# A change to a kernel

A Trainium2 kernel in Tile for eight cores. Each change is traced through the code before it is run; then its result is given, and at the end why.

## The inputs

From the reference program:

~~~python
kernel_name = 'mk_seq_postln_d1_jaxref_r4_9c2f24'
_drawn_inputs = setup_float32
def setup_float32(seed: int=0):
    np.random.seed(seed)
    _w = jnp.asarray
    def _L0_attn_setup():
        import jax, jax.numpy as jnp
        import numpy as np
        D_MODEL = 256
        NUM_HEADS = 16
        BATCH = 2
        SEQ = 512
        def _trunc_normal(key, shape, std):
            return jax.random.truncated_normal(key, -3.0, 3.0, shape, dtype=jnp.float32) * std
        key = jax.random.key(0)
        kx, kq, kk, kv, ko = jax.random.split(key, 5)
        std = (2.0 / (D_MODEL + D_MODEL)) ** 0.5
        return {'X': jax.random.normal(kx, (BATCH, SEQ, D_MODEL), dtype=jnp.float32), 'q_proj': _trunc_normal(kq, (D_MODEL, D_MODEL), std), 'k_proj': _trunc_normal(kk, (D_MODEL, D_MODEL), std), 'v_proj': _trunc_normal(kv, (D_MODEL, D_MODEL), std), 'o_proj': _trunc_normal(ko, (D_MODEL, D_MODEL), std)}
    _L0_attn_in = _L0_attn_setup()
    def _L0_ffn_setup():
        import jax, jax.numpy as jnp
        import numpy as np
        NUM_HEADS = 16
        TOP_K = 2
        key = jax.random.key(0)
        ks = jax.random.split(key, 5)
        B, S, D, E = (4, 512, 256, 8)
        scale = 0.02
        return {'x': jax.random.normal(ks[0], (B, S, D), dtype=jnp.float32), 'W_qkv': jax.random.normal(ks[1], (D, 3 * D), dtype=jnp.float32) * scale, 'b_qkv': jnp.zeros((3 * D,), dtype=jnp.float32), 'W_gate': jax.random.normal(ks[2], (D, E), dtype=jnp.float32) * scale, 'b_gate': jnp.zeros((E,), dtype=jnp.float32), 'W_experts': jax.random.normal(ks[3], (E, D, D), dtype=jnp.float32) * scale, 'b_experts': jnp.zeros((E, D), dtype=jnp.float32)}
    _L0_ffn_in = _L0_ffn_setup()
    _d = {'L0_attn_X': _L0_attn_in['X'], 'L0_attn_q_proj': _L0_attn_in['q_proj'], 'L0_attn_k_proj': _L0_attn_in['k_proj'], 'L0_attn_v_proj': _L0_attn_in['v_proj'], 'L0_attn_o_proj': _L0_attn_in['o_proj'], 'L0_ffn_W_qkv': _L0_ffn_in['W_qkv'], 'L0_ffn_b_qkv': _L0_ffn_in['b_qkv'], 'L0_ffn_W_gate': _L0_ffn_in['W_gate'], 'L0_ffn_b_gate': _L0_ffn_in['b_gate'], 'L0_ffn_W_experts': _L0_ffn_in['W_experts'], 'L0_ffn_b_experts': _L0_ffn_in['b_experts']}
    _x0 = _d['L0_attn_X']
    _d['L0_attn_X'] = jax.random.normal(jax.random.fold_in(jax.random.key(0), 1), (4, 2048, 256), dtype=_x0.dtype)
    del _x0
    return _d
def setup_float32(seed=0):
    import zlib
    import numpy as np
    out = dict(_drawn_inputs(seed))
    spreads = {'L0_ffn_b_qkv': (0.0, 0.1), 'L0_ffn_b_gate': (0.0, 0.1), 'L0_ffn_b_experts': (0.0, 0.33)}
    factors = {'L0_ffn_W_qkv': 4.558}
    for name, (base, spread) in spreads.items():
        noise = np.random.default_rng([zlib.crc32(name.encode()), seed]).standard_normal(out[name].shape)
        drawn = base * np.exp(spread * noise) if base else spread * noise
        out[name] = jnp.asarray(drawn.astype(out[name].dtype))
    for name, factor in factors.items():
        out[name] = (out[name] * factor).astype(out[name].dtype)
    return out
def setup_inputs():
    return {k: jnp.asarray(v).astype(jnp.bfloat16) for k, v in setup_float32(0).items()}
~~~

## The kernel

This version passes the check below. Parts that the changes do not touch are left out, as marked.

~~~python
import numpy as np
import concourse.bass as bass
from concourse import mybir
from concourse.kernels.custom_comms.subchip_allgather import tile_subchip_allgather
BF = mybir.dt.bfloat16
F32 = mybir.dt.float32
U32 = mybir.dt.uint32
AF = mybir.ActivationFunctionType
ALU = mybir.AluOpType
AX = mybir.AxisListType
PSUM = bass.MemoryType.PSUM
NPBF = mybir.dt.np(BF)
ROWSUM = 1e26
EPS = 1e-5
SCALE = 0.25
ONES2 = 0x3F803F80
LAG = 2
SLOT = 1815
WARM = 70
def input_shard_spec():
    return {}
class Lane:
    def __init__(self):
        self.q = []
    def add(self, cols, dve, name, fn, due=1e6, after=0.0):
        self.q.append((cols, dve, name, fn, due, after))
    def due(self):
        return min(x[4] - 0.75 * i for i, x in enumerate(self.q))
class Stream:
    def __init__(self, nc, ps, pp, lanes, done):
        self.nc, self.ps, self.pp, self.lanes, self.done = nc, ps, pp, lanes, done
        self.slot, self.pend, self.free, self.credit, self.early, self.now, self.cols = 0, [], 0.0, 0.0, {}, 0.0, 0
    def step(self, lane, at):
        cols, dve, name, fn, _, _ = lane.q.pop(0)
        fn()
        self.done.add(name)
        pe = cols * 0.52 + (70 if cols else 0) if self.slot < 70 else cols * 0.833 + (107 if cols else 0)
        self.credit -= pe
        self.cols += cols
        self.free = max(self.free, at) + pe + dve + 250
    def need(self, name):
        if name is None or name in self.done:
            return
        lane = next(l for l in self.lanes if any(x[2] == name for x in l.q))
        while name not in self.done:
            credit = self.credit
            self.step(lane, self.now)
            self.now += self.free - self.now
            self.credit = credit
    def bg(self, off):
        at = self.now + off
        if self.free > at + (450 if off < 1000 else 200) or self.credit < 250:
            return
        ready = [lane for lane in self.lanes if lane.q and lane.q[0][5] <= at]
        if ready:
            self.step(min(ready, key=Lane.due), at)
    def run(self, u):
        nc = self.nc
        for n in u["need"]:
            self.need(n)
        s = [self.ps.tile([128, 1024], F32, name="s", tag="s") for _ in range(2)]
        p = self.pp.tile([128, 2048], BF, name="p", tag="p")
        if self.slot < WARM:
            n = min(max(1150 - self.cols, 0 if self.slot in (1, 2, 3, 4) else 128), 1024)
            for i in range(0, n, 512):
                self.idle(s[0], i, min(n - i, 512))
            self.cols = 0
        u["qk"](s)
        w = u["width"]
        for i in range(2):
            if w == 512:
                nc.scalar.activation(p[:, i * 1024:(i + 1) * 1024], s[i][:], AF.Exp, scale=SCALE)
            else:
                nc.scalar.activation(p[:, i * 1024:(i + 1) * 1024].rearrange("p (b c) -> p b c", b=2)[:, :, 0:w],
                                     s[i][:].rearrange("p (b c) -> p b c", b=2)[:, :, 0:w], AF.Exp, scale=SCALE)
        u["mask"](p)
        part = u["width"] / 512
        self.credit = min(self.credit + part * (1150 if self.slot < 70 else 740), 1400)
        self.now += SLOT * part
        self.pend.append((self.slot, u, p))
        for i in range(2):
            if i:
                self.pv(self.slot - LAG)
            if (self.slot, i) in self.early:
                self.early[self.slot, i]()
                self.cols += 1200
            elif i == 0 or part == 1:
                self.bg((540, 1610)[i])
        self.slot += 1
    def pv(self, upto, force=False):
        closed = False
        while self.pend and self.pend[0][0] <= upto:
            _, u, p = self.pend[0]
            if u["first"] and closed and not force:
                break
            self.pend.pop(0)
            for n in u["vneed"]:
                self.need(n)
            u["pv"](p)
            if u["done"]:
                u["done"]()
                closed = True
    def finish(self):
        for l in self.lanes:
            while l.q:
                self.step(l, self.now)
        while self.pend:
            self.pv(self.slot, True)
def fallback(tc, ins, X, out, c_idf, c_row, c_qpos, c_iota):
    nc = tc.nc
    with (
        tc.tile_pool(name="fc", bufs=1) as cp,
        tc.tile_pool(name="fw", bufs=1) as wp,
        tc.tile_pool(name="fs", bufs=1, space=PSUM) as ps,
        tc.tile_pool(name="fm", bufs=2, space=PSUM) as pm,
    ):
        def const(shape, name, dt=F32):
            return cp.tile(shape, dt, name="f_" + name, tag="f_" + name)
        def work(shape, name, dt=F32):
            return wp.tile(shape, dt, name="f_" + name, tag="f_" + name)
        def bank():
            return pm.tile([128, 512], F32, name="f_m", tag="f_m")
        def load32(name, src, shape):
            b = work(shape, "lb", BF)
            nc.sync.dma_start(out=b[:], in_=src)
            t = const(shape, name)
            nc.vector.tensor_copy(t[:], b[:])
            return t
        def loadt(name, src):
            b = load32(name, src.rearrange("(r p) d -> p r d", p=128), [128, 2, 256])
            t = const([128, 2, 256], name + "_tr")
            m = bank()
            for r in range(2):
                for kt in range(2):
                    nc.tensor.transpose(m[:, (kt * 2 + r) * 128:(kt * 2 + r + 1) * 128],
                                        b[:, r, kt * 128:(kt + 1) * 128], idf[:])
            nc.vector.tensor_copy(t[:].rearrange("p k c -> p (k c)"), m[:])
            return t
# ... lines 139 to 155 left out
        wq, wk, wv, wo = [loadt(n, ins[f"L0_attn_{n}_proj"]) for n in "qkvo"]
# ... lines 157 to 164 left out
        xT = const([128, 2, 2048], "xT")
        V = const([128, 16, 256], "V")
        O = const([128, 16, 256], "O")
        qT = const([16, 2048], "qT")
        kT = const([16, 2048], "kT")
        def blk(t, j):
            return t[:, bass.ds(j, 1), :].rearrange("p o d -> p (o d)")
        def norm(y, dst):
            st, mv = work([128, 6], "st"), work([128, 2], "mv")
            nc.vector.bn_stats(st[:], y[:])
            nc.vector.bn_aggr(mv[:], st[:])
            rs, rr = work([128, 1], "rs"), work([128, 1], "rr")
            nc.vector.tensor_scalar(rs[:], mv[:, 1:2], EPS, None, ALU.add)
            nc.gpsimd.tensor_tensor(rr[:], rs[:], neg[:], ALU.pow)
            nc.vector.tensor_scalar(dst, y[:], mv[:, 0:1], rr[:], ALU.subtract, ALU.mult)
        def attention(qw, kw, vw, bias, causal):
# ... lines 181 to 196 left out
            with tc.For_i(0, 16) as h:
# ... lines 198 to 211 left out
                with tc.For_i(0, 16) as j:
                    qj = work([16, 128], "qj")
                    nc.vector.tensor_copy(qj[:], qT[:, bass.ds(j * 128, 128)])
                    s = ps.tile([128, 2048], F32, name="f_s", tag="f_s")
# ... lines 216 to 309 left out
def kernel(tc, ins, outs):
    nc = tc.nc
    X = ins["L0_attn_X"]
# ... lines 313 to 315 left out
    c_half = nc.inline_tensor(np.tile(np.array([[0.0, 1.0], [1.0, 0.0]])[:, None], (1, 128, 1)).astype(np.float32),
                              name="c_half")
    c_idf = nc.inline_tensor(ident.astype(np.float32), name="c_idf")
    c_row = nc.inline_tensor(np.arange(2048.0)[None].astype(np.float32), name="c_row")
    c_qpos = nc.inline_tensor((np.arange(128.0)[:, None] + 128 * np.arange(16.0)[None]).astype(np.float32),
                              name="c_qpos")
    c_first = nc.inline_tensor((np.arange(8.0) == 0)[:, None].astype(np.float32), name="c_first")
    c_iota = nc.inline_tensor(np.tile(np.arange(8.0), (128, 1)).astype(np.float32), name="c_iota")
    ag_in = [nc.dram_tensor(f"ag_in{i}", [128, 4096], BF) for i in range(2)]
    ag_out = [nc.dram_tensor(f"ag_out{i}", [2, 128, 4096], BF) for i in range(2)]
    urgent, floats, prep, misc, own, loads, fill = [Lane() for _ in range(7)]
    done = set()
    with (
        tc.tile_pool(name="c", bufs=1) as cp,
        tc.tile_pool(name="p", bufs=LAG + 2) as pp,
        tc.tile_pool(name="w", bufs=2) as wp,
        tc.tile_pool(name="s", bufs=3, space=PSUM) as ps,
        tc.tile_pool(name="a", bufs=1, space=PSUM) as pa,
        tc.tile_pool(name="m", bufs=1, space=PSUM) as pm,
        tc.manual_schedule(),
    ):
        stream = Stream(nc, ps, pp, [urgent, floats, prep, misc, own, loads, fill], done)
        def const(shape, dt, name, tag=None):
            return cp.tile(shape, dt, name=name, tag=tag or name)
        def bank(dt=F32, n=512, name="m"):
            return pm.tile([128, n], dt, name=name, tag="m")
# ... lines 342 to 345 left out
        wk = const([128, 2, 256], BF, "wk")
        wv = const([128, 2, 256], BF, "wv")
        wo = const([128, 2, 256], BF, "wo")
        def wload(eng, t, name):
            eng.dma_start(out=t[:], in_=ins[name].rearrange("(r p) d -> p r d", p=128))
        nc.scalar.dma_start(out=idb[:], in_=c_id[:])
        wload(nc.scalar, wk, "L0_attn_k_proj")
# ... lines 353 to 357 left out
        def xload(t, i, h):
            nc.sync.dma_start(
                out=xs[t][:, 4 * h:4 * h + 4, :].rearrange("p (m i) d -> p m i d", i=2)[:, :, i, :],
                in_=xv[bass.ds(batch, 1), i, bass.ds(who[(t + i) % 2], 1), :, 2 * h:2 * h + 2, :]
                .rearrange("o u p m d -> p (o u m) d"))
# ... lines 363 to 387 left out
        wkT = const([128, 2, 16, 32], BF, "wkT")
        wqT = const([128, 2, 16, 32], BF, "wqT")
# ... lines 390 to 392 left out
        V1 = const([128, 2, 8, 16, 32], BF, "V1")
# ... lines 394 to 401 left out
        def u32(ap):
            return ap.bitcast(U32)
        nc.gpsimd.memset(u32(warm[:]), 0)
        for t in (wkT, wqT):
            nc.vector.memset(u32(t[:].rearrange("p k h c -> p (k h) c")[:, :, 16:32]), 0)
        for t in range(2):
            nc.vector.memset(u32(V1[:, t, 0:4].rearrange("p j h c -> p (j h) c")[:, :, 16:32]), ONES2)
        nc.gpsimd.memset(ones_r[:], 1.0)
        nc.gpsimd.memset(neghalf[:], -0.5)
        for t in range(2):
            nc.gpsimd.memset(u32(V1[:, t, 4:8].rearrange("p j h c -> p (j h) c")[:, :, 16:32]), ONES2)
        for t in (wq2, wk2):
            nc.gpsimd.memset(u32(t[:].rearrange("p k h c -> p (k h) c")[:, :, 16:32]), 0)
        nc.gpsimd.memset(u32(b2r[:].rearrange("p k h c -> p (k h c)")), 0)
        dummy = wp.tile([128, 8], F32, name="dummy", tag="dummy")
        nc.scalar.activation(dummy[:], warm[:, 0:8], AF.Exp)
        wps = ps.tile([128, 1024], F32, name="wps", tag="s")
        for i in range(6):
            nc.tensor.matmul(wps[:, 0:512], lhsT=warm[:, 0:128], rhs=warm[:], start=True, stop=True)
        def idle(s, i, n):
            nc.tensor.matmul(s[:, i:i + n], lhsT=warm[:, 0:128], rhs=warm[:, 0:n], start=True, stop=True)
        stream.idle = idle
        def copy(eng, o, i):
            if eng == "v":
                nc.vector.tensor_copy(o, i)
            else:
                nc.scalar.copy(o, i)
        def wtrans(src, dst, padded, eng, s):
            for r in range(2):
                for kt in range(2):
                    nc.tensor.transpose(s[:, (kt * 2 + r) * 128:(kt * 2 + r + 1) * 128],
                                        src[:, r, kt * 128:(kt + 1) * 128], idb[:])
            if padded:
                copy(eng, dst[:].rearrange("p k h c -> p (k h) c")[:, :, 0:16],
                     s[:].rearrange("p (m c) -> p m c", c=16))
            else:
                copy(eng, dst[:].rearrange("p k c -> p (k c)"), s[:])
        wvT = const([128, 2, 256], BF, "wvT")
        woT = const([128, 2, 256], BF, "woT")
        xT = const([128, 2, 2, 1024], BF, "xT")
        KT1 = const([128, 4, 2, 1024], BF, "KT1")
        QT1 = const([128, 4, 1024], BF, "QT1")
        def start_bank(i, dt=F32):
            if i % 2:
                return bank(dt)
            return pa.tile([128, 512], dt, name="sb", tag="acc")
        def xtrans(j0, t, kt, eng, s):
            for j in range(4):
                nc.tensor.transpose(s[:, j * 128:(j + 1) * 128], xs[t][:, j0 + j, kt * 128:(kt + 1) * 128], idb[:])
            copy(eng, xT[:, kt, t, j0 * 128:(j0 + 4) * 128], s[:])
        def proj_k(h2, g, t, eng, m):
            c = slice(h2 * 512, h2 * 512 + 512)
            for kt in range(2):
                nc.tensor.matmul(m[:], lhsT=wkT[:, kt, 4 * g:4 * g + 4, :], rhs=xT[:, kt, t, c],
                                 start=(kt == 0), stop=(kt == 1))
            copy(eng, KT1[:, g, t, c], m[:])
        def proj_q(h2, g, eng, m):
            c = slice(h2 * 512, h2 * 512 + 512)
            for kt in range(2):
                nc.tensor.matmul(m[:], lhsT=wqT[:, kt, 4 * g:4 * g + 4, :], rhs=xT[:, kt, 0, c],
                                 start=(kt == 0), stop=(kt == 1))
            copy(eng, QT1[:, g, c], m[:])
        def sbank(dt=F32):
            return ps.tile([128, 512], dt, name="sbk", tag="s")
        def proj_k_half(qt, g, t):
            c = slice(qt * 256, qt * 256 + 256)
            m = bank()
            for kt in range(2):
                nc.tensor.matmul(m[:, 0:256], lhsT=wkT[:, kt, 4 * g:4 * g + 4, :], rhs=xT[:, kt, t, c],
                                 start=(kt == 0), stop=(kt == 1))
            nc.vector.tensor_copy(KT1[:, g, t, c], m[:, 0:256])
        def proj_q_half(qt, g):
            c = slice(qt * 256, qt * 256 + 256)
            m = bank()
            for kt in range(2):
                nc.tensor.matmul(m[:, 0:256], lhsT=wqT[:, kt, 4 * g:4 * g + 4, :], rhs=xT[:, kt, 0, c],
                                 start=(kt == 0), stop=(kt == 1))
            nc.vector.tensor_copy(QT1[:, g, c], m[:, 0:256])
        def proj_v_half(t, j):
            m = bank()
            for kt in range(2):
                nc.tensor.matmul(m[:, 0:256], lhsT=xT[:, kt, t, j * 128:(j + 1) * 128], rhs=wvT[:, kt, :],
                                 start=(kt == 0), stop=(kt == 1))
            nc.vector.tensor_copy(V1[:, t, j, :, 0:16], m[:, 0:256].rearrange("p (m c) -> p m c", c=16))
        def start():
            wtrans(wk, wkT, True, "v", start_bank(0, BF))
            wtrans(wq, wqT, True, "a", start_bank(1, BF))
            xtrans(0, 0, 0, "v", sbank(BF))
            xtrans(0, 0, 1, "a", sbank(BF))
            mk, mq, mr = start_bank(0), start_bank(1), sbank()
            for m, w, c in ((mk, wkT, slice(0, 128)), (mq, wqT, slice(0, 512)), (mr, wkT, slice(128, 512))):
                for kt in range(2):
                    nc.tensor.matmul(m[:, c], lhsT=w[:, kt, 0:4, :], rhs=xT[:, kt, 0, c],
                                     start=(kt == 0), stop=(kt == 1))
            nc.vector.tensor_copy(KT1[:, 0, 0, 0:128], mk[:, 0:128])
            nc.vector.tensor_copy(QT1[:, 0, 0:256], mq[:, 0:256])
            nc.scalar.copy(QT1[:, 0, 256:512], mq[:, 256:512])
            nc.vector.tensor_copy(KT1[:, 0, 0, 128:512], mr[:, 128:512])
        start()
        def b2col():
            m = bank()
            for i in range(2):
                for g in range(4):
                    nc.tensor.matmul(m[:, i * 4 + g:i * 4 + g + 1], lhsT=b2r[:, i, 4 * g:4 * g + 4, :],
                                     rhs=ones_r[:, 0:1], start=True, stop=True)
            nc.vector.tensor_copy(b2c[:], m[:, 0:8])
        def vbias():
            m = bank()
            nc.tensor.matmul(m[:, 0:256], lhsT=ones_r[:], rhs=bqkv_r[:, 512:768], start=True, stop=True)
            nc.tensor.matmul(m[:, 256:264], lhsT=ones_r[:], rhs=bg_r[:], start=True, stop=True)
            nc.vector.tensor_copy(vb[:], m[:, 0:264])
        b2c = const([128, 8], F32, "b2c")
        vb = const([128, 264], F32, "vb")
        def wprep():
            for i in range(2):
                dst = (wq2, wk2)[i]
                for kt in range(2):
                    nc.gpsimd.tensor_copy(dst[:, kt, :, 0:16],
                                          wqkv[:, kt, i * 256:i * 256 + 256].rearrange("p (h c) -> p h c", c=16))
                nc.gpsimd.tensor_copy(b2r[:, i, :, 0:16],
                                      bqkv_r[:, i * 256:i * 256 + 256].rearrange("p (h c) -> p h c", c=16))
        def prep_v(j):
            for t in range(2):
                prep.add(512, 340, f"v{t}{j}", lambda t=t: proj_v_half(t, j), 28 + j - 4)
        KF = const([128, 4, 256], BF, "KF")
        QF = const([128, 4, 256], BF, "QF")
        VF = [const([128, 2, 16, 32], BF, f"VF{i}") for i in range(2)]
        def float_kq(T, g):
            c = slice(T * 512, T * 512 + 512)
            for dst, src in ((KF, KT1[:, g, 1, c]), (QF, QT1[:, g, c])):
                nc.sync.dma_start(out=dst[:, g, :].rearrange("p (m q) -> p m q", m=2),
                                  in_=src.rearrange("p (m i q) -> p m i q", m=2, i=2)[:, :, bass.ds(who[1], 1), :]
                                  .rearrange("p m o q -> p m (o q)"))
        def float_v(T):
            nc.sync.dma_start(out=VF[0][:].rearrange("p m h c -> p m (h c)"),
                              in_=V1[:, 1, 4 * T:4 * T + 4].rearrange("p (m i) h c -> p m i (h c)", i=2)
                              [:, :, bass.ds(who[1], 1), :].rearrange("p m o c -> p m (o c)"))
        def later(name):
            floats.add(0, 1100, name, float_mask, stream.slot + 3, stream.now + 4500)
        def float_mask():
            for i in (1, 0):
                nc.vector.tensor_scalar(VF[i][:].rearrange("p m h c -> p (m h c)"),
                                        VF[0][:].rearrange("p m h c -> p (m h c)"), hs[:, i:i + 1], None, ALU.mult)
        def first_v(j, i):
            m = start_bank(i)
            for t in range(2):
                for kt in range(2):
                    nc.tensor.matmul(m[:, t * 256:(t + 1) * 256], lhsT=xT[:, kt, t, j * 128:(j + 1) * 128],
                                     rhs=wvT[:, kt, :], start=(kt == 0), stop=(kt == 1))
            nc.vector.tensor_copy(V1[:, :, j, :, 0:16], m[:].rearrange("p (t h c) -> p t h c", t=2, c=16))
            for t in range(2):
                done.add(f"v{t}{j}")
        def prep_k(qt, g):
            for t in range(2):
                prep.add(512, 340, f"k{qt}{g}{t}", lambda t=t: proj_k_half(qt, g, t),
                         5 * g if qt < 2 else 26 + 8 * g)
        def prep_q(qt, g):
            prep.add(512, 340, f"q{qt}{g}", lambda: proj_q_half(qt, g), 5 * g if qt < 2 else 20 + 8 * g)
        for g in range(1, 4):
            for qt in range(2) if g > 1 else ():
                prep_k(qt, g)
            for qt in range(2) if g > 1 else ():
                prep_q(qt, g)
            if g == 1:
                prep.add(1024, 600, "k011", lambda: proj_k(0, 1, 1, "v", bank()), 6)
            prep.add(0, 0, f"f0{g}", lambda g=g: float_kq(0, g), 5 * g)
        prep.add(512, 350, "woT", lambda: wtrans(wo, woT, False, "v", bank(BF)), 24)
        for t in range(2):
            for kt in range(2):
                prep.add(512, 350, f"xt{t}{kt}", lambda t=t, kt=kt: xtrans(4, t, kt, "v", bank(BF)), 20 + 4 * t)
        for g in range(4):
            for qt in (2, 3):
                prep_q(qt, g)
            for qt in (2, 3):
                prep_k(qt, g)
                if g == 0:
                    prep_v(2 * qt)
                    prep_v(2 * qt + 1)
            if g == 0:
                prep.add(0, 0, "", lambda: (float_v(1), later("fv1")), 29)
            prep.add(0, 0, f"f1{g}", lambda g=g: float_kq(1, g), 26 + 8 * g)
        misc.add(0, 0, "wprep", wprep, 24)
        misc.add(100, 200, "b2c", b2col, 38)
        misc.add(400, 350, "vb", vbias, 38)
        def early_qk(g):
            proj_q(0, g, "v", bank())
            done.update(f"q{i}{g}" for i in range(2))
        stream.early = {
            (0, 0): lambda: (xtrans(0, 1, 0, "v", start_bank(0, BF)), xtrans(0, 1, 1, "v", start_bank(1, BF)),
                             wtrans(wv, wvT, False, "v", start_bank(0, BF))),
            (0, 1): lambda: None,
            (1, 0): lambda: (proj_k(0, 0, 1, "v", start_bank(1)), float_kq(0, 0), first_v(0, 0)),
            (1, 1): lambda: first_v(1, 1),
            (2, 0): lambda: first_v(3, 1),
            (2, 1): lambda: first_v(2, 1),
            (3, 0): lambda: (float_v(0), later("fv0"), early_qk(1)),
            (3, 1): lambda: (proj_k(0, 1, 0, "v", bank()), done.update(("k010", "k110"))),
        }
        done.add("f00")
        def l1_phase(T, fin):
            b = 4 * T
            banks = [[(t, j, 0)] for j in range(b) for t in range(2)]
            banks += [[(0, b, 0)], [(0, b + 1, 1), (0, b + 3, 3)], [(0, b + 2, 2), (1, b + 1, 2)],
                      [(1, b, 1), (1, b + 2, 3)], [(2, 0, 0), (2, 1, 2)]]
            for g in range(4):
                acc = {}
                for bi, bk in enumerate(banks):
                    stream.run(l1_pass(T, g, bk, bi == 0, bi == len(banks) - 1, acc, fin))
        def l1_pass(T, g, bk, first, last, acc, fin):
            need = [] if (T == 0 and g == 0) else [f"q{2 * T + i}{g}" for i in range(2)]
            vneed = []
            pieces, c = [], 0
            for (t, j, s) in bk:
                if t == 2:
                    need.append(f"f{T}{g}")
                    vneed.append(f"fv{T}")
                else:
                    if (j // 4, g) != (0, 0):
                        need.append("k011" if (j // 4, g, t) == (0, 1, 1) else f"k{j // 2}{g}{t}")
                    vneed.append(f"v{t}{j}")
                n = 128 if t == 2 else 512 - 128 * s
                pieces.append((t, j, s, c, n))
                c += n
            row = lambda h: slice(32 * h, 32 * h + 32)
            def qk(sc):
                for t, j, s, c, n in pieces:
                    for h in range(4):
                        c0 = (h % 2) * 512 + c
                        if t == 2:
                            k, q = KF[row(h), g, j * 128:(j + 1) * 128], QF[row(h), g, j * 128:(j + 1) * 128]
                        else:
                            k = KT1[row(h), g, t, j * 128:(j + 1) * 128]
                            q = QT1[row(h), g, T * 512 + 128 * s:T * 512 + 512]
                        nc.tensor.matmul(sc[h // 2][:, c0:c0 + n], lhsT=k, rhs=q, start=True, stop=True)
            def mask(p):
                for t, j, s, c, n in pieces:
                    if t == 0 and j >= 4 * T:
                        for i in range(2):
                            v = p[:, 1024 * i:1024 * i + 1024].rearrange("p (b c) -> p b c", b=2)[:, :, c:c + 128]
                            nc.gpsimd.affine_select(out=v, in_=v, pattern=[[0, 2], [1, 128]], compare_op=ALU.is_ge,
                                                    fill=0.0, base=0, channel_multiplier=-1)
            def pv(p):
                if first:
                    acc["t"] = pa.tile([128, 512], F32, name="acc", tag="acc")
                mm = []
                for t, j, s, c, n in pieces:
                    if t == 2:
                        mm += [(VF[i][:, j], 128 * (s + i), 128, c) for i in range(2)]
                    else:
                        mm.append((V1[:, t, j], 128 * s, n, c))
                for i, (v, o, n, c) in enumerate(mm):
                    for h in range(4):
                        nc.tensor.matmul(acc["t"][row(h), o:o + n], lhsT=v[:, 4 * g + h, :],
                                         rhs=p[:, h * 512 + c:h * 512 + c + n], start=first and i == 0,
                                         stop=last and i == len(mm) - 1)
            return dict(qk=qk, mask=mask, pv=pv, need=need, vneed=vneed, width=c, first=first,
                        done=(lambda: fin(g, acc["t"])) if last else None)
# ... lines 659 to 663 left out
        on1 = const([128, 4, 16, 16], BF, "on1")
# ... lines 665 to 667 left out
        def ln_stats(y, nq, splits):
            mv = wp.tile([128, nq, 2], F32, name="mv", tag=f"mv{nq}")
            for q in range(nq):
                nc.vector.bn_aggr(mv[:, q, :], y[:, q].rearrange("p s c -> p (s c)"))
            rs = wp.tile([128, nq, 1], F32, name="rs", tag=f"rs{nq}")
            nc.vector.tensor_scalar(rs[:], mv[:, :, 1:2], EPS, None, ALU.add)
            rr = wp.tile([128, nq, 1], F32, name="rr", tag=f"rr{nq}")
            nc.gpsimd.tensor_tensor(rr[:], rs[:], neghalf[:, 0:nq].rearrange("p (q o) -> p q o", o=1), ALU.pow)
            return mv, rr
        def normed(ob, nq, put):
            m = bank(BF)
            for q in range(nq):
                nc.tensor.transpose(m[:, q * 128:(q + 1) * 128], ob[:, q * 128:(q + 1) * 128], idb[:])
            mm = m[:, 0:nq * 128].rearrange("p (q h c) -> p q h c", h=4, c=32)
            r = wp.tile([128, 4, 4, 1], F32, name="rl", tag="rl")
            nc.vector.reciprocal(r[:, 0:nq], mm[:, :, :, 16:17])
            put(mm[:, :, :, 0:16], r)
            rr, o = r[:, 0:nq].rearrange("p q h o -> p q (h o)"), ok[:, 0:nq]
            nc.vector.scalar_tensor_tensor(o, rr, 1.0 / ROWSUM, o, ALU.is_ge, ALU.mult)
            nc.vector.scalar_tensor_tensor(o, rr, ROWSUM, o, ALU.is_le, ALU.mult)
        def l1_fin(T):
            def fin(g, t):
                ob = wp.tile([128, 512], BF, name="ob", tag="ob")
                nc.vector.tensor_copy(ob[:], t[:])
                def put(v, r):
                    nc.vector.tensor_tensor(on1[:, :, 4 * g:4 * g + 4, :], v, r[:].to_broadcast([128, 4, 4, 16]), ALU.mult)
                urgent.add(512, 600, f"on{T}{g}", lambda: normed(ob, 4, put), stream.slot + 2, stream.now + 2300)
                if g == 3:
                    l1_tail(T)
            return fin
        def l1_otr(q0):
            m = bank(BF)
            for q in range(2):
                for k in range(2):
                    nc.tensor.transpose(m[:, (q * 2 + k) * 128:(q * 2 + k + 1) * 128],
                                        on1[:, q0 + q, 8 * k:8 * k + 8, :].rearrange("p h c -> p (h c)"), idb[:])
            nc.vector.tensor_copy(oTn[:, q0:q0 + 2].rearrange("p q k c -> p (q k c)"), m[:])
        lnst = {}
        def l1_oproj(T, q0):
# ... lines 707 to 713 left out
            y = wp.tile([128, 2, 256], F32, name="y", tag="y")
            nc.vector.tensor_tensor(y[:], m[:].rearrange("p (q d) -> p q d", q=2), xs[0][:, b:b + 2, :], ALU.add)
            st = wp.tile([128, 2, 1, 6], F32, name="st", tag="st")
# ... lines 717 to 719 left out
        def l1_norm(T, q0):
            y, mv, rr = lnst[T, q0]
            b = 4 * T + q0
            for q in range(2):
                nc.vector.tensor_scalar(x1f[:, b + q, :], y[:, q, :], mv[:, q, 0:1], rr[:, q, :],
                                        ALU.subtract, ALU.mult)
            nc.gpsimd.tensor_copy(x1b[:, b:b + 2, :], x1f[:, b:b + 2, :])
        def l1_x1T(T, q0):
            b = 4 * T + q0
            m = bank(BF)
            for q in range(2):
                for k in range(2):
                    nc.tensor.transpose(m[:, (k * 2 + q) * 128:(k * 2 + q + 1) * 128],
                                        x1b[:, b + q, k * 128:(k + 1) * 128], idb[:])
            nc.vector.tensor_copy(x1T[:, :, b * 128:(b + 2) * 128], m[:].rearrange("p (k q) -> p k q", k=2))
        def q2_proj(T, g, hh):
            stream.need("vb")
            m = bank()
            c = slice(T * 512 + hh * 256, T * 512 + hh * 256 + 256)
            for kt in range(2):
                nc.tensor.matmul(m[:, 0:256], lhsT=wq2[:, kt, 4 * g:4 * g + 4, :], rhs=x1T[:, kt, c],
                                 start=(kt == 0), stop=(kt == 1))
            nc.vector.tensor_scalar(QT2[:, g, c], m[:, 0:256], b2c[:, g:g + 1], None, ALU.add)
# ... lines 743 to 745 left out
        def k2_proj(T, g, hh):
            stream.need("vb")
            m = bank()
            c = slice(hh * 256, hh * 256 + 256)
            for kt in range(2):
                nc.tensor.matmul(m[:, 0:256], lhsT=wk2[:, kt, 4 * g:4 * g + 4, :],
                                 rhs=x1T[:, kt, T * 512 + hh * 256:T * 512 + hh * 256 + 256],
                                 start=(kt == 0), stop=(kt == 1))
            nc.vector.tensor_scalar(kst[:, g, c], m[:, 0:256], b2c[:, 4 + g:5 + g], None, ALU.add)
        def v2_proj(T, a):
            m = bank()
            for kt in range(2):
                nc.tensor.matmul(m[:, 0:256], lhsT=x1T[:, kt, (4 * T + a) * 128:(4 * T + a + 1) * 128],
                                 rhs=wqkv[:, kt, 512:768], start=(kt == 0), stop=(kt == 1))
            nc.vector.tensor_tensor(vst[:, a, :, 0:16], m[:, 0:256].rearrange("p (m c) -> p m c", c=16),
                                    vb[:, 0:256].rearrange("p (m c) -> p m c", c=16), ALU.add)
        def gather(T):
            stream.need("f13")
            nc.sync.dma_start(out=ag_in[T][:, 0:2048], in_=kst[:].rearrange("p g k -> p (g k)"))
            nc.sync.dma_start(out=ag_in[T][:, 2048:4096], in_=vst[:].rearrange("p k h c -> p (k h c)"))
            tile_subchip_allgather(tc, ag_out[T][:], ag_in[T][:], replica_groups=pairs)
            gathered(T)
            done.add(f"KV{T}")
        def gathered(T):
            for r in range(2):
                c = T * 1024 + r * 512
                nc.sync.dma_start(out=KT2[:, :, c:c + 512], in_=ag_out[T][r][:, 0:2048].rearrange("p (g k) -> p g k", g=4))
                nc.sync.dma_start(out=V2[:, T * 8 + 4 * r:T * 8 + 4 * r + 4].rearrange("p k h c -> p (k h c)"),
                                  in_=ag_out[T][r][:, 2048:4096])
# ... lines 775 to 799 left out
        def gate(T):
# ... lines 801 to 807 left out
            lg = wp.tile([128, 4, 8], F32, name="lg", tag="lg")
            nc.vector.tensor_tensor(lg[:], m[:, 0:32].rearrange("p (q e) -> p q e", e=8),
                                    vb[:, 256:264].rearrange("p (o e) -> p o e", o=1).to_broadcast([128, 4, 8]), ALU.add)
            mx = wp.tile([128, 4, 8], F32, name="mx", tag="mx")
            ix = wp.tile([128, 4, 8], U32, name="ix", tag="ix")
# ... lines 813 to 816 left out
            ixf = wp.tile([128, 4, 2], F32, name="ixf", tag="ixf")
            nc.vector.tensor_copy(ixf[:], ix[:, :, 0:2])
            sh = wp.tile([128, 4, 8], F32, name="sh", tag="sh")
            nc.vector.tensor_tensor(sh[:], lg[:], mx[:, :, 0:1].to_broadcast([128, 4, 8]), ALU.subtract)
            ex = wp.tile([128, 4, 8], F32, name="ex", tag="ex")
            fill.q.insert(0, (0, 0, "", lambda: gate2(T, sh, ex, ixf), 1e6, 0.0))
        def gate2(T, sh, ex, ixf):
            nc.scalar.activation(ex[:], sh[:], AF.Exp)
            fill.q.insert(0, (0, 2000, "", lambda: gate3(T, ex, ixf), 1e6, 0.0))
        def gate3(T, ex, ixf):
            b0 = 4 * T
            sm = wp.tile([128, 4, 1], F32, name="sm", tag="sm")
            nc.vector.reduce_sum(sm[:], ex[:], axis=AX.X)
            rsm = wp.tile([128, 4, 1], F32, name="rsm", tag="rsm")
            nc.vector.reciprocal(rsm[:], sm[:])
            sel = wp.tile([128, 4, 8], F32, name="sel", tag="sel")
            se2 = wp.tile([128, 4, 8], F32, name="se2", tag="se2")
# ... lines 834 to 839 left out
            cb = wp.tile([128, 4, 8], BF, name="cb", tag="cb")
            nc.vector.tensor_copy(cb[:], cmb[:, b0:b0 + 4, :])
            fill.q.insert(0, (512, 350, "", lambda: gate4(T, cb), 1e6, 0.0))
        def gate4(T, cb):
            m = bank(BF)
            for q in range(4):
                nc.tensor.transpose(m[0:8, q * 128:(q + 1) * 128], cb[:, q, :], idb[:])
            cT = wp.tile([8, 512], BF, name="cT", tag="cT")
            nc.vector.tensor_copy(cT[:], m[0:8, :])
            fill.q.insert(0, (600, 600, "", lambda: gate5(T, cT, 0), 1e6, 0.0))
            fill.q.insert(1, (600, 600, "", lambda: gate5(T, cT, 2), 1e6, 0.0))
        def gate5(T, cT, q0):
            m = bank()
            for q in range(2):
                nc.tensor.matmul(m[:, q * 256:(q + 1) * 256], lhsT=cT[:, (q0 + q) * 128:(q0 + q + 1) * 128],
                                 rhs=be_s[:], start=True, stop=True)
            b = 4 * T + q0
            nc.vector.tensor_tensor(macc[:, b:b + 2, :], m[:].rearrange("p (q d) -> p q d", q=2),
                                    x1f[:, b:b + 2, :], ALU.add)
        def moe(b, e):
            m = bank()
            for kt in range(2):
                nc.tensor.matmul(m[:, 0:256], lhsT=x1T[:, kt, b * 128:(b + 1) * 128], rhs=we[:, kt, e, :],
                                 start=(kt == 0), stop=(kt == 1))
            nc.vector.scalar_tensor_tensor(macc[:, b, :], m[:, 0:256], cmb[:, b, e:e + 1], macc[:, b, :],
                                           ALU.mult, ALU.add)
        def moe_all(T):
            fill.add(200, 2200, f"gate{T}", lambda: gate(T))
            for q in range(4):
                for e in range(8):
                    fill.add(512, 400, f"moe{T}{q}{e}", lambda q=q, e=e: moe(4 * T + q, e))
        def l2_pass(q0, nq, g, kbs, first, last, acc, fin):
# ... lines 872 to 874 left out
            def qk(sc):
                for i, kb in enumerate(kbs):
                    for h in range(4):
                        c0 = (h % 2) * 512 + i * nq
                        nc.tensor.matmul(sc[h // 2][:, c0:c0 + nq], lhsT=KT2[row(h), g, kb * 128:(kb + 1) * 128],
                                         rhs=QT2[row(h), g, q0:q0 + nq], start=True, stop=True)
            def pv(p):
                if first:
                    acc["t"] = pa.tile([128, 512], F32, name="acc2", tag="acc")
                for i, kb in enumerate(kbs):
                    for h in range(4):
                        c0 = h * 512 + i * nq
                        nc.tensor.matmul(acc["t"][row(h), 0:nq], lhsT=V2[:, kb, 4 * g + h, :], rhs=p[:, c0:c0 + nq],
                                         start=first and i == 0, stop=last and i == len(kbs) - 1)
            return dict(qk=qk, mask=lambda p: None, pv=pv, need=need, vneed=[], width=nq * len(kbs), first=first,
                        done=(lambda: fin(g, acc["t"])) if last else None)
        def l2_phase(q0, nq, kbs, fin):
            pack = 512 // nq
            for g in range(4):
                acc = {}
                for i in range(0, len(kbs), pack):
                    stream.run(l2_pass(q0, nq, g, kbs[i:i + pack], i == 0, i + pack >= len(kbs), acc, fin))
        unsafe = []
        def verdict(flags):
            good = wp.tile([128, 1], F32, name="good", tag="good")
            nc.vector.tensor_reduce(good[:], flags, axis=AX.X, op=ALU.min)
            one = wp.tile([128, 1], F32, name="one", tag="one")
            nc.vector.memset(one[:], 1.0)
            m = bank()
            nc.tensor.matmul(m[0:1, 0:1], lhsT=good[:], rhs=one[:], start=True, stop=True)
            bad = wp.tile([1, 1], F32, name="bad", tag="bad")
            nc.vector.tensor_scalar(bad[:], m[0:1, 0:1], 127.5, first[:], ALU.is_lt, ALU.mult)
            badi = wp.tile([1, 1], mybir.dt.int32, name="badi", tag="badi")
            nc.vector.tensor_copy(badi[:], bad[:])
            unsafe.append(nc.values_load(badi[:], min_val=0, max_val=1))
        oP = const([128, 2, 4, 512], F32, "oP", "KT1")
        def keep(T):
            def fin(g, t):
                nc.vector.tensor_copy(oP[:, T, g], t[:])
            return fin
        def l2_fin(q0, nq, tail=False):
            nb = nq // 128
            b = q0 // 128
            y = const([128, nb, 256], F32, f"y{q0}", f"y2_{q0}")
            st = const([128, nb, 4, 6], F32, f"st{q0}", f"st2_{q0}")
            mine = const([128, nb * 256 + 2], BF, f"mine{q0}", f"mine_{q0}")
            def fin(g, t):
                ob = wp.tile([128, 512], BF, name="ob", tag="ob")
                if tail:
                    for q in range(nb):
                        stream.need(f"moe{b // 4}{(b + q) % 4}7")
                c0 = q0 % 512
                nc.vector.tensor_tensor(ob[:, 0:nq], t[:, 0:nq], oP[:, q0 // 512, g, c0:c0 + nq], ALU.add)
                def put(v, r):
                    c = slice(64 * g, 64 * g + 64)
                    nc.vector.tensor_tensor(y[:, :, c].rearrange("p q (h c) -> p q h c", c=16), v,
                                            r[:, 0:nb].to_broadcast([128, nb, 4, 16]), ALU.mult)
                    if tail:
                        nc.vector.tensor_tensor(y[:, :, c], y[:, :, c], macc[:, b:b + nb, c], ALU.add)
                        for q in range(nb):
                            nc.vector.bn_stats(st[:, q, g, :], y[:, q, c])
                if tail and g == 3:
                    normed(ob, nb, put)
                    norm()
                    final()
                    return
                urgent.add(512, 700, "", lambda: normed(ob, nb, put), stream.slot + 2, stream.now + 2300)
                if g == 3:
                    def rest():
                        for q in range(nb):
                            fill.add(0, 1300, "", lambda q=q: late(q))
                        fill.add(0, 1500, "", norm)
                        fill.add(0, 0, "", final)
                    urgent.add(0, 0, "", rest)
            def late(q):
                nc.vector.tensor_tensor(y[:, q, :], y[:, q, :], macc[:, b + q, :], ALU.add)
                for g in range(4):
                    nc.vector.bn_stats(st[:, q, g, :], y[:, q, 64 * g:64 * g + 64])
            def norm():
                mv, rr = ln_stats(st, nb, 4)
                for q in range(nb):
                    nc.vector.tensor_scalar(mine[:, q * 256:(q + 1) * 256], y[:, q, :], mv[:, q, 0:1], rr[:, q, :],
                                            ALU.subtract, ALU.mult)
# ... lines 958 to 1002 left out
~~~

## The check

Each version is built for the chip and then run in the instruction-level simulator with its race detector on. The run must end, and the outputs must be finite and agree with the reference within bounds. A version can fail by a data race, a semaphore race, a deadlock, NaN or inf, wrong values, a read of memory that it has not written, or a refusal by the build. The simulator fills memory that was never written with NaN and refuses most reads of bytes that still belong to an earlier tile. Tile gives a tile its slot at its first write; tiles of one tag take their slots in the order in which the code first writes them, while other ready work may be reordered; a deadlock over slots is found when the kernel is built. The race detector takes semaphore waits and drains, with what follows from them, as order. Queue order serves between TensorE's matmuls and transposes, except in the row-tile case below; on another engine it does not order a compute instruction's write after an earlier compute instruction's read, whatever the distance. It also counts as data races, when nothing orders them, two engines on one PSUM bank and 32-partition quadrant, reads included; two matmuls from different row tiles of one tiling mode into one bank and quadrant; and two Pool instructions in which different Q7 cores both read or both write the same 16 partitions, the cores being counted from each operand's start partition. A wait on an engine's compute instruction covers its earlier compute instructions. Most reads of SBUF or PSUM bytes last written under another tensor's name are refused, padding included.

## Change 1, to the kernel above

~~~diff
--- before.py
+++ after.py
@@ -17,6 +17,7 @@
 LAG = 2
 SLOT = 1815
 WARM = 70
+CATCH = 20
 def input_shard_spec():
     return {}
 class Lane:
@@ -80,13 +81,15 @@
         self.pend.append((self.slot, u, p))
         for i in range(2):
             if i:
-                self.pv(self.slot - LAG)
+                self.pv(self.slot - self.lag())
             if (self.slot, i) in self.early:
                 self.early[self.slot, i]()
                 self.cols += 1200
             elif i == 0 or part == 1:
                 self.bg((540, 1610)[i])
         self.slot += 1
+    def lag(self):
+        return LAG + 2 if self.slot < CATCH else LAG
     def pv(self, upto, force=False):
         closed = False
         while self.pend and self.pend[0][0] <= upto:
@@ -327,7 +330,7 @@
     done = set()
     with (
         tc.tile_pool(name="c", bufs=1) as cp,
-        tc.tile_pool(name="p", bufs=LAG + 2) as pp,
+        tc.tile_pool(name="p", bufs=LAG + 4) as pp,
         tc.tile_pool(name="w", bufs=2) as wp,
         tc.tile_pool(name="s", bufs=3, space=PSUM) as ps,
         tc.tile_pool(name="a", bufs=1, space=PSUM) as pa,
@@ -463,26 +466,6 @@
             copy(eng, QT1[:, g, c], m[:])
         def sbank(dt=F32):
             return ps.tile([128, 512], dt, name="sbk", tag="s")
-        def proj_k_half(qt, g, t):
-            c = slice(qt * 256, qt * 256 + 256)
-            m = bank()
-            for kt in range(2):
-                nc.tensor.matmul(m[:, 0:256], lhsT=wkT[:, kt, 4 * g:4 * g + 4, :], rhs=xT[:, kt, t, c],
-                                 start=(kt == 0), stop=(kt == 1))
-            nc.vector.tensor_copy(KT1[:, g, t, c], m[:, 0:256])
-        def proj_q_half(qt, g):
-            c = slice(qt * 256, qt * 256 + 256)
-            m = bank()
-            for kt in range(2):
-                nc.tensor.matmul(m[:, 0:256], lhsT=wqT[:, kt, 4 * g:4 * g + 4, :], rhs=xT[:, kt, 0, c],
-                                 start=(kt == 0), stop=(kt == 1))
-            nc.vector.tensor_copy(QT1[:, g, c], m[:, 0:256])
-        def proj_v_half(t, j):
-            m = bank()
-            for kt in range(2):
-                nc.tensor.matmul(m[:, 0:256], lhsT=xT[:, kt, t, j * 128:(j + 1) * 128], rhs=wvT[:, kt, :],
-                                 start=(kt == 0), stop=(kt == 1))
-            nc.vector.tensor_copy(V1[:, t, j, :, 0:16], m[:, 0:256].rearrange("p (m c) -> p m c", c=16))
         def start():
             wtrans(wk, wkT, True, "v", start_bank(0, BF))
             wtrans(wq, wqT, True, "a", start_bank(1, BF))
@@ -521,8 +504,7 @@
                 nc.gpsimd.tensor_copy(b2r[:, i, :, 0:16],
                                       bqkv_r[:, i * 256:i * 256 + 256].rearrange("p (h c) -> p h c", c=16))
         def prep_v(j):
-            for t in range(2):
-                prep.add(512, 340, f"v{t}{j}", lambda t=t: proj_v_half(t, j), 28 + j - 4)
+            prep.add(1024, 600, f"v{j}", lambda: proj_v(j, bank()), 28 + j - 4)
         KF = const([128, 4, 256], BF, "KF")
         QF = const([128, 4, 256], BF, "QF")
         VF = [const([128, 2, 16, 32], BF, f"VF{i}") for i in range(2)]
@@ -542,60 +524,52 @@
             for i in (1, 0):
                 nc.vector.tensor_scalar(VF[i][:].rearrange("p m h c -> p (m h c)"),
                                         VF[0][:].rearrange("p m h c -> p (m h c)"), hs[:, i:i + 1], None, ALU.mult)
-        def first_v(j, i):
-            m = start_bank(i)
+        def proj_v(j, m):
             for t in range(2):
                 for kt in range(2):
                     nc.tensor.matmul(m[:, t * 256:(t + 1) * 256], lhsT=xT[:, kt, t, j * 128:(j + 1) * 128],
                                      rhs=wvT[:, kt, :], start=(kt == 0), stop=(kt == 1))
             nc.vector.tensor_copy(V1[:, :, j, :, 0:16], m[:].rearrange("p (t h c) -> p t h c", t=2, c=16))
-            for t in range(2):
-                done.add(f"v{t}{j}")
-        def prep_k(qt, g):
-            for t in range(2):
-                prep.add(512, 340, f"k{qt}{g}{t}", lambda t=t: proj_k_half(qt, g, t),
-                         5 * g if qt < 2 else 26 + 8 * g)
-        def prep_q(qt, g):
-            prep.add(512, 340, f"q{qt}{g}", lambda: proj_q_half(qt, g), 5 * g if qt < 2 else 20 + 8 * g)
+            done.add(f"v{j}")
+        def prep_k(h2, g, t, due):
+            prep.add(1024, 600, f"k{h2}{g}{t}", lambda: proj_k(h2, g, t, "v", bank()), due)
+        def prep_q(h2, g, due):
+            prep.add(1024, 600, f"q{h2}{g}", lambda: proj_q(h2, g, "v", bank()), due)
         for g in range(1, 4):
-            for qt in range(2) if g > 1 else ():
-                prep_k(qt, g)
-            for qt in range(2) if g > 1 else ():
-                prep_q(qt, g)
-            if g == 1:
-                prep.add(1024, 600, "k011", lambda: proj_k(0, 1, 1, "v", bank()), 6)
-            prep.add(0, 0, f"f0{g}", lambda g=g: float_kq(0, g), 5 * g)
-        prep.add(512, 350, "woT", lambda: wtrans(wo, woT, False, "v", bank(BF)), 24)
+            if g > 1:
+                prep_q(0, g, 5 * g)
+                prep_k(0, g, 0, 5 * g)
+            prep_k(0, g, 1, 5 * g + 2)
+            prep.add(0, 0, f"f0{g}", lambda g=g: float_kq(0, g), 5 * g + 2)
         for t in range(2):
             for kt in range(2):
                 prep.add(512, 350, f"xt{t}{kt}", lambda t=t, kt=kt: xtrans(4, t, kt, "v", bank(BF)), 20 + 4 * t)
-        for g in range(4):
-            for qt in (2, 3):
-                prep_q(qt, g)
-            for qt in (2, 3):
-                prep_k(qt, g)
-                if g == 0:
-                    prep_v(2 * qt)
-                    prep_v(2 * qt + 1)
-            if g == 0:
-                prep.add(0, 0, "", lambda: (float_v(1), later("fv1")), 29)
+            if t == 0:
+                prep_q(1, 0, 20)
+                prep_k(1, 0, 0, 24)
+                prep.add(512, 350, "woT", lambda: wtrans(wo, woT, False, "v", bank(BF)), 24)
+        prep_k(1, 0, 1, 26)
+        for j in range(4, 8):
+            prep_v(j)
+        prep.add(0, 0, "", lambda: (float_v(1), later("fv1")), 29)
+        prep.add(0, 0, "f10", lambda: float_kq(1, 0), 29)
+        for g in range(1, 4):
+            prep_q(1, g, 20 + 8 * g)
+            prep_k(1, g, 0, 26 + 8 * g)
+            prep_k(1, g, 1, 26 + 8 * g)
             prep.add(0, 0, f"f1{g}", lambda g=g: float_kq(1, g), 26 + 8 * g)
         misc.add(0, 0, "wprep", wprep, 24)
         misc.add(100, 200, "b2c", b2col, 38)
         misc.add(400, 350, "vb", vbias, 38)
-        def early_qk(g):
-            proj_q(0, g, "v", bank())
-            done.update(f"q{i}{g}" for i in range(2))
         stream.early = {
-            (0, 0): lambda: (xtrans(0, 1, 0, "v", start_bank(0, BF)), xtrans(0, 1, 1, "v", start_bank(1, BF)),
-                             wtrans(wv, wvT, False, "v", start_bank(0, BF))),
-            (0, 1): lambda: None,
-            (1, 0): lambda: (proj_k(0, 0, 1, "v", start_bank(1)), float_kq(0, 0), first_v(0, 0)),
-            (1, 1): lambda: first_v(1, 1),
-            (2, 0): lambda: first_v(3, 1),
-            (2, 1): lambda: first_v(2, 1),
-            (3, 0): lambda: (float_v(0), later("fv0"), early_qk(1)),
-            (3, 1): lambda: (proj_k(0, 1, 0, "v", bank()), done.update(("k010", "k110"))),
+            (0, 0): lambda: (xtrans(0, 1, 0, "v", start_bank(0, BF)), xtrans(0, 1, 1, "v", start_bank(1, BF))),
+            (0, 1): lambda: (wtrans(wv, wvT, False, "v", start_bank(0, BF)), proj_k(0, 0, 1, "v", start_bank(1))),
+            (1, 0): lambda: (float_kq(0, 0), proj_v(0, start_bank(0))),
+            (1, 1): lambda: proj_v(1, start_bank(1)),
+            (2, 0): lambda: proj_v(3, start_bank(0)),
+            (2, 1): lambda: (proj_q(0, 1, "v", start_bank(1)), done.add("q01")),
+            (3, 0): lambda: (proj_k(0, 1, 0, "v", start_bank(0)), done.add("k010")),
+            (3, 1): lambda: (proj_v(2, start_bank(1)), float_v(0), later("fv0")),
         }
         done.add("f00")
         def l1_phase(T, fin):
@@ -608,7 +582,7 @@
                 for bi, bk in enumerate(banks):
                     stream.run(l1_pass(T, g, bk, bi == 0, bi == len(banks) - 1, acc, fin))
         def l1_pass(T, g, bk, first, last, acc, fin):
-            need = [] if (T == 0 and g == 0) else [f"q{2 * T + i}{g}" for i in range(2)]
+            need = [] if (T == 0 and g == 0) else [f"q{T}{g}"]
             vneed = []
             pieces, c = [], 0
             for (t, j, s) in bk:
@@ -617,8 +591,8 @@
                     vneed.append(f"fv{T}")
                 else:
                     if (j // 4, g) != (0, 0):
-                        need.append("k011" if (j // 4, g, t) == (0, 1, 1) else f"k{j // 2}{g}{t}")
-                    vneed.append(f"v{t}{j}")
+                        need.append(f"k{j // 4}{g}{t}")
+                    vneed.append(f"v{j}")
                 n = 128 if t == 2 else 512 - 128 * s
                 pieces.append((t, j, s, c, n))
                 c += n
@@ -917,7 +891,7 @@
             b = q0 // 128
             y = const([128, nb, 256], F32, f"y{q0}", f"y2_{q0}")
             st = const([128, nb, 4, 6], F32, f"st{q0}", f"st2_{q0}")
-            mine = const([128, nb * 256 + 2], BF, f"mine{q0}", f"mine_{q0}")
+            mine = const([128, nb * 256 + 2], BF, f"mine{q0}", "on1" if tail else f"mine_{q0}")
             def fin(g, t):
                 ob = wp.tile([128, 512], BF, name="ob", tag="ob")
                 if tail:
~~~

### Trace

1. The hunks, in order.
   - `CATCH = 20` is added.
   - `run` calls `self.pv(self.slot - self.lag())`, with lag 4 below slot 20 and 2 after.
   - Pool `p` goes from 4 to 6 buffers of 4096 bytes.
   - The half projections and `proj_v_half` go. `prep_v`, `prep_k` and `prep_q` now queue full 512-column items in the single `m` bank, and `first_v` becomes `proj_v`.
   - Done-names become `v{j}`, `q{T}{g}` and `k{j//4}{g}{t}`.
   - The `prep` order and the `early` table are rewritten (tags `acc` and `m`).
   - `mine` of the tail block moves to tag `on1`.

2. Slot lag and pool `p`. At slot s below 20, `pend` holds s-4 to s before the pop, which is five live tiles. Slot 0's tile is consumed at slot 4 and slot 6 is the first to need its buffer back, so six buffers are enough. At slot 20 the list is 16 to 20, and `pv(18)` pops 16, 17 and 18. Slot 21 pops 19, and the steady lag of 2 then needs three or four. No exp waits for a PV matmul that is issued after it.

3. The `acc` bank (one buffer) is now shared with more start-up work. Could the first accumulator be opened before an early piece asks for the same slot? Slots 0 to 3 call `pv(-4)` to `pv(-1)` and pop nothing. Slot 4 pops pass 0 and opens `acc["t"]`. The last `start_bank(0)` is in `(3, 0)`, and its `copy` out follows in the same call. `(3, 1)` uses `start_bank(1)`, tag `m`. So each `acc` tile is written and read before the next one's first write.

4. Does an accumulator open while another is open? With T=0 a head group is five passes: slots 0-4, 5-9, 10-14 and 15-19. Pass 4 is popped at slot 8 and its `done` copies the bank to `ob`. Pass 5 (`first`) is popped at slot 9. Pass 14 goes at 18 and pass 15 at 19. At slot 20 the three pops 16-18 hold neither a first nor a last. The last one, 19, is popped at 21 and pass 20 at 22. The `closed` break is not bypassed.

5. Early table, producers against readers.
   - `(0, 0)` writes `xT[:, kt, 1, 0:512]`.
   - `(0, 1)` writes `wvT`, then `proj_k(0, 0, 1)` reads that `xT` and writes `KT1[:, 0, 1, 0:512]`.
   - `(1, 0)` runs `float_kq(0, 0)`, reading that `KT1` and the `QT1[:, 0, 0:512]` from `start`. `proj_v(0)` reads `wvT`.
   - Slot 2's qk reads t=1, j=1, written at `(0, 1)`. Slot 4 reads `KF` and `QF`.
   - `q01` is made at `(2, 1)` and `k010` at `(3, 0)`; slot 5 is the first reader of both.
   
   Every producer is traced before its reader.

6. V side. v0, v1, v3 and v2 are made at `(1,0)`, `(1,1)`, `(2,0)` and `(3,1)`. `float_v(0)` copies `V1[:, 1, 0:4]`, so it needs all four; it stands after `proj_v(2, start_bank(1))` in the same tuple. Pass 0 asks for `v0` at slot 4, and pass 2 asks for `v2` at slot 6. Pass 4 asks for `fv0` at slot 8; `later("fv0")` queued it at slot 3, so `need` finds a lane. `proj_v` opens its t=1 group only after the t=0 group has ended, so the cleared has-written bits of the bank cut no open sum.

7. Names. T=0, g=1 asks `q01`, `k010` and, at slot 7, `k011`, which is `prep_k(0, 1, 1, 7)`. g=2 and 3 ask `q02/q03`, `k020/k021` and `k030/k031`, all added. T=1 asks `q1g`, `k0g0/k0g1` for j<4, and `k1g0/k1g1` for j=4 to 7. For g=0 and j<4 the test `(j // 4, g) != (0, 0)` asks nothing. `v4` to `v7` come from `prep_v`. No printed request lacks a producer. Hidden requests cannot be traced.

8. Order within `prep`, which `need` pops from the front. xt00 and xt01 precede q10 and k100; xt10 and xt11 precede k101 and v4-v7. Those precede `float_v(1)`, and then f10. Each `f1g` follows q1g, k1g0 and k1g1. `fv1` enters `floats` only when `float_v(1)` is popped. Slot 32's `need("f10")` forces that before the pass's `vneed`, so `next(...)` cannot fail.

9. Suspicion: the queue is shorter now (`float_v(1)` was about the 36th item, now the 23rd). Can it overwrite `VF[0]` before pass 19's PV, issued at slot 21? Before it stand 14 items of 1024 columns and 5 of 512.
   - A 1024 item costs 602+600+250 = 1452. Issued at offset 540 it leaves `free` at 1992, above 1610+200, so the second call is refused. That is one such item per full slot.
   - A half slot after one is also refused: 907+450 is less than 1452.
   - From slot 4 to the first call of slot 21 there are about 15 usable places. The 14 large items plus roughly three slots of small ones already exceed them, before the three `on0g` items and `float_mask`.
   
   Forced items end at `f03`, slot 19, well before the remaining list. `float_v(1)` therefore falls several slots after 21.

10. The same question for `KF` and `QF`: `f10` rewrites `[:, 0]`, last read at slot 4, and it follows item 23. `f11` follows later still against slot 9, and `f13` against slot 19. All are traced after their old readers, and Tile adds the write-after-read waits.

11. `mine` under tag `on1`. `on1` is 4·16·16·2 = 2048 bytes. With nb of 1 or 2 `mine` is 516 or 1028 bytes, so it fits. Its first printed write is in `norm`, reached in the tail only at g == 3 after `stream.need(f"moe...7")`. The `moe` items read `x1T`, made from `on1` through `l1_otr`, so every printed `on1` access is earlier. The two extra columns are handled in `final`, which is left out. Only `norm`'s writes are visible. Whether several blocks pass `tail=True` is also left out; each would be a new tile taking the slot in turn.

12. Space. `p` grows by 8192 bytes and the alias gives back about 0.5 to 1 KiB. Several `const` lines are omitted, so the total cannot be formed. The printed tiles show a rather full SBUF, which leaves a refusal for space as the main uncertainty. PSUM stays at 3·2 + 1 + 1 = 8 banks.

13. Operands. `proj_k` and `proj_q` write 512 fp32 columns, exactly one bank, and VectorE copies them to bf16 SBUF. The Trainium skill's PSUM page limits one matmul output to one bank, which is kept. The matmuls have K=128 and a full-height output, so no new row-tile pair meets in one bank.

14. Weighing: tiles, names and accumulator order all close. The riskiest new access is the earlier-queued `float_v(1)` write of `VF[0]`, closed by the pacing test `self.free > at + (450 if off < 1000 else 200)`. Second comes the `on1` alias, closed by `stream.need(f"moe{b // 4}{(b + q) % 4}7")`. The remaining risk is space. The forecast is that the version passes.

Verdict before the run: it passes the check (chance of passing: 85 in 100).

### Result

The version passed the check.

## Why change 1 passed

A near version was refused by the build:

~~~text
ValueError: I-284 (InstTensorCopy): ins[0], tensor 'm_280', is in PSUM, which the Pool engine (nc.gpsimd) cannot read or write, and the compiler refuses it. Issue this instruction on nc.vector or nc.scalar, or give it a tensor in SBUF
~~~

From that version to this one (the hunks that bear on the fault; 2 others are left out):

~~~diff
--- before.py
+++ after.py
@@ -426,8 +426,5 @@
         stream.idle = idle
         def copy(eng, o, i):
-            if eng == "vp":
-                nc.vector.tensor_copy(o[:, 0:256], i[:, 0:256])
-                nc.gpsimd.tensor_copy(o[:, 256:512], i[:, 256:512])
-            elif eng == "v":
+            if eng == "v":
                 nc.vector.tensor_copy(o, i)
             else:
@@ -533,12 +530,10 @@
                     nc.tensor.matmul(m[:, t * 256:(t + 1) * 256], lhsT=xT[:, kt, t, j * 128:(j + 1) * 128],
                                      rhs=wvT[:, kt, :], start=(kt == 0), stop=(kt == 1))
-            for t in range(2):
-                (nc.vector, nc.gpsimd)[t].tensor_copy(V1[:, t, j, :, 0:16],
-                                                      m[:, t * 256:t * 256 + 256].rearrange("p (h c) -> p h c", c=16))
+            nc.vector.tensor_copy(V1[:, :, j, :, 0:16], m[:].rearrange("p (t h c) -> p t h c", t=2, c=16))
             done.add(f"v{j}")
         def prep_k(h2, g, t, due):
-            prep.add(1024, 380, f"k{h2}{g}{t}", lambda: proj_k(h2, g, t, "vp", bank()), due)
+            prep.add(1024, 600, f"k{h2}{g}{t}", lambda: proj_k(h2, g, t, "v", bank()), due)
         def prep_q(h2, g, due):
-            prep.add(1024, 380, f"q{h2}{g}", lambda: proj_q(h2, g, "vp", bank()), due)
+            prep.add(1024, 600, f"q{h2}{g}", lambda: proj_q(h2, g, "v", bank()), due)
         for g in range(1, 4):
             if g > 1:
@@ -569,10 +564,10 @@
         stream.early = {
             (0, 0): lambda: (xtrans(0, 1, 0, "v", start_bank(0, BF)), xtrans(0, 1, 1, "v", start_bank(1, BF))),
-            (0, 1): lambda: (wtrans(wv, wvT, False, "v", start_bank(0, BF)), proj_k(0, 0, 1, "vp", start_bank(1))),
+            (0, 1): lambda: (wtrans(wv, wvT, False, "v", start_bank(0, BF)), proj_k(0, 0, 1, "v", start_bank(1))),
             (1, 0): lambda: (float_kq(0, 0), proj_v(0, start_bank(0))),
             (1, 1): lambda: proj_v(1, start_bank(1)),
             (2, 0): lambda: proj_v(3, start_bank(0)),
-            (2, 1): lambda: (proj_q(0, 1, "vp", start_bank(1)), done.add("q01")),
-            (3, 0): lambda: (proj_k(0, 1, 0, "vp", start_bank(0)), done.add("k010")),
+            (2, 1): lambda: (proj_q(0, 1, "v", start_bank(1)), done.add("q01")),
+            (3, 0): lambda: (proj_k(0, 1, 0, "v", start_bank(0)), done.add("k010")),
             (3, 1): lambda: (proj_v(2, start_bank(1)), float_v(0), later("fv0")),
         }
~~~

The change turns half-width projections into full 512-column ones in PSUM, each emptied by one copy. That copy is where it could most easily have broken. `proj_v` keeps it right with `nc.vector.tensor_copy(V1[:, :, j, :, 0:16], ...)`, and `proj_k` and `proj_q` do so by passing "v" to `copy`, which selects `nc.vector.tensor_copy(o, i)`.

The near version gave half of each copy to Pool: `nc.gpsimd.tensor_copy(o[:, 256:512], i[:, 256:512])` under "vp", and the t=1 half in `proj_v`. Its message names an InstTensorCopy whose ins[0], `m_280`, is in PSUM. The tensor comes from `bank`, whose name is "m". The instruction is likely the "vp" copy of `proj_k(0, 0, 1, "vp", start_bank(1))`, the first such copy traced. The message does not name the call.

The rule that decides it is in the message and in the Trainium skill's PSUM page: Pool can neither read nor write PSUM.

The order also holds. Lag 4 leaves five live `p` tiles against six buffers, and `(3, 1)` runs `proj_v(2, ...)` before `float_v(0)`. The pass shows that the build found room for the two extra `p` buffers.

On a chip. No chip run of this version is shown, and a pass in the simulator leaves that open.

The trace in hindsight. The forecast was right. Step 13 decided it for the copies: VectorE empties the full banks.

Step 9 is false in "Forced items end at `f03`, slot 19": slot 20 also asks for `q10`, the 13th item of `prep`. Its finding stands. If that request pops `q10`, `float_v(1)` is the 23rd, ten items further on, with at most three background calls left before the PV of pass 19. If background calls popped `q10` earlier, the finding rests on the pacing estimate of step 9. Its other counts recount: 14 large items, 5 small ones, cost 1452, `free` at 1992.

The result settles the space doubt of step 12. Steps 7, 11 and 12 rested partly on left-out lines (hidden requests, `final`, omitted tiles), and step 9 on an estimate of "about 15" places.

To carry over. When a change widens matmul outputs and rewrites the copies that empty them, check that every copy out of PSUM is on VectorE or ScalarE. When it also shortens a work queue, list every forced request, including the next phase's first, before judging when a shared buffer is rewritten.
